# Three-layer feature-cross network over gathered embeddings with a dense top

A Trainium2 kernel in raw Bass, and a series of changes to it. Each change is traced through the code, then its result is given.

The kernel crosses 39 gathered 16-wide embeddings through three product layers for 512 samples and finishes with a small ReLU network. Four groups of 128 samples give 16 tiles of 512 columns, and each tile is a step of up to 18 items: layer-two items `L1` on the current tile, and items `A` and `B` that build layer one of the next. Per item the tensor engine replicates rows into a `rep` bank and the vector engine multiplies, except for `A`, which the scalar engine copies; per unit (`unit_of`) the scalar engine takes the F32R high part, gpsimd and vector take the low part, and the tensor engine contracts into `acc0` or `acc1`. The two `side` banks serve the transposes, the layer-three sums and the dense top, while sync copies rotated quadrants of `x1_rot`. Each engine runs its own program, and only counted semaphores order one against another.

## The inputs

The reference program's inputs, by name, type and shape:

~~~text
dense_ctx: float32 [512, 16]
ids: int32 [512, 39]
tbl_0: float32 [1250, 16]
tbl_1: float32 [12500, 16]
tbl_2: float32 [1250, 16]
tbl_3: float32 [1000, 16]
tbl_4: float32 [125000, 16]
tbl_5: float32 [1000, 16]
tbl_6: float32 [12500, 16]
tbl_7: float32 [12500, 16]
tbl_8: float32 [1000, 16]
tbl_9: float32 [1250, 16]
tbl_10: float32 [12500, 16]
tbl_11: float32 [1250, 16]
tbl_12: float32 [1000, 16]
tbl_13: float32 [1250, 16]
tbl_14: float32 [1000, 16]
tbl_15: float32 [1000, 16]
tbl_16: float32 [12500, 16]
tbl_17: float32 [1250, 16]
tbl_18: float32 [12500, 16]
tbl_19: float32 [1250, 16]
tbl_20: float32 [125000, 16]
tbl_21: float32 [1000, 16]
tbl_22: float32 [1000, 16]
tbl_23: float32 [12500, 16]
tbl_24: float32 [1000, 16]
tbl_25: float32 [1250, 16]
tbl_26: float32 [1250, 16]
tbl_27: float32 [1250, 16]
tbl_28: float32 [12500, 16]
tbl_29: float32 [12500, 16]
tbl_30: float32 [12500, 16]
tbl_31: float32 [125000, 16]
tbl_32: float32 [12500, 16]
tbl_33: float32 [12500, 16]
tbl_34: float32 [12500, 16]
tbl_35: float32 [125000, 16]
tbl_36: float32 [1000, 16]
tbl_37: float32 [125000, 16]
tbl_38: float32 [12500, 16]
W_top1: float32 [400, 512]
b_top1: float32 [512]
W_top2: float32 [512, 256]
b_top2: float32 [256]
W_top3: float32 [256, 1]
L0_rec_f0: float32 [1521, 128]
L0_rec_f1: float32 [4992, 128]
L0_rec_f2: float32 [4992, 128]
~~~

## The kernel

This version passes the check below.

~~~python
from contextlib import ExitStack
import numpy as np
import concourse.bass as bass
from concourse import mybir
F32 = mybir.dt.float32
F32R = mybir.dt.float32r
I32 = mybir.dt.int32
ALU = mybir.AluOpType
ACT = mybir.ActivationFunctionType
AX_X = mybir.AxisListType.X
B = 512
F = 39
D = 16
M = 128
P = 128
FEATURES = 3 * M + 16
H1, H2 = 512, 256
COLS = 512
BLK = 8
GROUPS = B // P
TPG = 4
TILES = GROUPS * TPG
NBLK = COLS // P
LO = 64
KX = LO + F
FG = 10
ROT = 4
C0 = 7
FS = F + 1
SEL_REP = 0
SEL_A = FG
SEL_B = FG + 1
NSEL = FG + 1 + C0
SEL_COLS = NSEL * P + FS
UNITS = FG + 2
SPLIT = 3
WHOLE0 = 3
ITEMS = FG + 1 + C0
AHEAD = 4
def items_of(step):
    cross = [("L1", g) for g in range(FG)]
    if step.place == TILES - 1:
        return cross
    if step.place < 0:
        return [None] * FG + [("A", 0)] + [("B", c) for c in range(C0)]
    first = L0_AT[step.q]
    return cross[:first] + [("A", 0)] + [("B", c) for c in range(C0)] + cross[first:]
def unit_of(step, k):
    items = items_of(step)
    kind, n = items[k]
    if kind == "B":
        at = items.index(("A", 0))
        return at + (0 if n <= WHOLE0 else 1)
    at = items.index(("A", 0)) if ("A", 0) in items else len(items)
    return k if k < at else k - ITEMS + UNITS
def splits_at(item):
    return item is not None and (item[0] == "L1" or item in (("B", 2), ("B", C0 - 1)))
def contracts_at(item):
    return item is not None and (item[0] == "L1" or item in (("B", WHOLE0), ("B", C0 - 1)))
class Step:
    def __init__(self, value, place, group):
        self.value, self.place, self.group = value, place, group
    @property
    def q(self):
        return self.place % TPG
    def back(self, n=1):
        return Step(self.value - n, self.place - n, None)
def units_through(step, u):
    return step.value * UNITS + (2 + u + 1)
def reps_through(step, k):
    return step.value * ITEMS + (1 + C0 + k + 1)
def products_through(step, k, part=1):
    count = {"L1": 2, "A": 0, "B": 1}
    names = items_of(step)[:k + 1]
    here = sum(count[it[0]] for it in names if it is not None)
    if names[-1] is not None and names[-1][0] == "L1" and part == 0:
        here -= 1
    if step.place < 0:
        return here
    return step.value * (2 * FG + C0) + (C0 + here)
def fields_before(q, u):
    order = (3, 0, 1, 2)
    return sum(sum(GATHER_AT[x]) for x in order[:order.index(q)]) + sum(GATHER_AT[q][:u])
def ring(u):
    return u % 3
def bank(k):
    return (1 + C0 + k) % 3
S_AT_LAST = (1, 2, 3, 4, 5)
L0_AT = (4, 4, 4, 4)
S_AT = {0: (1, 3, 4, 5, 6), 1: (1, 3, 5, 7, 9), 2: (1, 3, 5, 7, 9), 3: (1, 3, 5, 7, 9)}
L2_AT = (8, 10, 12)
TOP_AT = (14, 16, 17)
PREP_AT = (13, 13, 14, 15)
X0D_AT = (13, 14)
L2_CUT = (0, 13, 26, F)
DIAG_AT = {0: 13, 1: 13, 2: 13, 3: 13}
LAG = 2
X1_LAG = 1
WARM = (12, 9, 34)
GATHER_AT = {
    3: (0, 0, 1, 0, 2, 1, 1, 1, 1, 1, 1, 0),
    0: (1, 1, 1, 1, 2, 2, 1, 2, 2, 2, 2, 1),
    1: (0, 1, 1, 0, 1, 1, 1, 1, 0, 1, 1, 0),
    2: (0, 1, 0, 1, 1, 1, 0, 0, 0, 0, 0, 0),
}
LAST_GATHER = 2 * TPG - 2
def cross_network(nc, ids, tables, w0a, w0b, w1, w1_w, w2, wt1, bt1, wt2, bt2, wt3, dense_t, selectors, identity, mask8, out):
    with ExitStack() as ctx:
        def sb(name, shape, dt=F32):
            return ctx.enter_context(nc.sbuf_tensor(name, shape, dt))
        def ps(name, shape):
            return ctx.enter_context(nc.psum_tensor(name, shape, F32))
        def sem(name):
            return ctx.enter_context(nc.semaphore(name))
        w1_hi = sb("w1_hi", [P, FG * SPLIT, M], F32R)
        w1_lo = sb("w1_lo", [P, FG * SPLIT, M], F32R)
        w1_whole = sb("w1_whole", [P, FG, M])
        w0_hi = sb("w0_hi", [P, C0, M], F32R)
        w0_lo = sb("w0_lo", [P, C0, M], F32R)
        w0_whole = sb("w0_whole", [P, M])
        w2_sb = sb("w2_sb", [P, F, M])
        wt1_sb = sb("wt1_sb", [P, 4, H1])
        wt2_sb = sb("wt2_sb", [P, H1 // P, H2])
        wt3_sb = sb("wt3_sb", [P, H2 // P])
        bt1_sb = sb("bt1_sb", [P, H1 // P])
        bt2_sb = sb("bt2_sb", [P, H2 // P])
        sel = sb("sel", [KX, SEL_COLS], F32R)
        ident = sb("ident", [P, P])
        mask_sb = sb("mask_sb", [P, BLK])
        tick = sb("tick", [1, 1])
        ids_now = sb("ids_now", [P, F], I32)
        emb = sb("emb", [P, F, D])
        x0_cols = sb("x0_cols", [KX, TPG * COLS], F32R)
        x0_last = sb("x0_last", [KX, COLS], F32R)
        x0_three = sb("x0_three", [P, COLS])
        x0_rows = sb("x0_rows", [P, TPG * NBLK, FS])
        z = sb("z", [P, 2, SPLIT, COLS])
        z_whole = sb("z_whole", [P, 3, COLS])
        z_hi = sb("z_hi", [P, 3, SPLIT, COLS], F32R)
        z_lo = sb("z_lo", [P, 3, SPLIT, COLS], F32R)
        x1_rot = sb("x1_rot", [P, 2, ROT, COLS])
        x2_sb = sb("x2_sb", [P, COLS])
        x2_rows = sb("x2_rows", [P, NBLK, P])
        diag = sb("diag", [P, NBLK, BLK, FS])
        s_sb = sb("s_sb", [P, FS, P])
        r0_tile = sb("r0_tile", [P, 2, NBLK * BLK])
        r0_sb = sb("r0_sb", [P, P])
        r2_sb = sb("r2_sb", [P, P])
        dense_sb = sb("dense_sb", [16, P])
        h1_sb = x2_rows
        h2_sb = sb("h2_sb", [P, H2 // P, P])
        y_sb = sb("y_sb", [1, P])
        w1_raw = s_sb[:, 0:FG * SPLIT, :]
        zf = z[:, :, :, :].rearrange("p a b n -> p (a b n)")
        w0a_raw = x1_rot[:, 0, :, :].rearrange("p a n -> p (a n)")[:, 0:C0 * M].rearrange("p (c m) -> p c m", c=C0)
        w0b_raw = x1_rot[:, 0, :, :].rearrange("p a n -> p (a n)")[:, C0 * M:2 * C0 * M].rearrange("p (c m) -> p c m", c=C0)
        w0_raw = x1_rot[:, 1, :, :].rearrange("p a n -> p (a n)")[:, 0:C0 * M].rearrange("p (c m) -> p c m", c=C0)
        sel_raw = zf[0:KX, 0:SEL_COLS]
        rep = [ps(f"rep{i}", [P, COLS]) for i in range(3)]
        acc0 = ps("acc0", [P, COLS])
        acc1 = [ps(f"acc1_{i}", [P, COLS]) for i in range(2)]
        side = [ps("side_t", [P, COLS]), ps("side_s", [P, COLS])]
        ids_in = sem("ids_in")
        weights_in = sem("weights_in")
        w1_in = sem("w1_in")
        nearly = sem("nearly")
        top_in = sem("top_in")
        dense_in = sem("dense_in")
        blank = sem("blank")
        w0_sum = sem("w0_sum")
        w_hi_done = sem("w_hi_done")
        w_lo_done = sem("w_lo_done")
        gathered = sem("gathered")
        prep_t = sem("prep_t")
        cols_hi = sem("cols_hi")
        cols_lo = sem("cols_lo")
        rows_t = sem("rows_t")
        rows_in = sem("rows_in")
        last_in = sem("last_in")
        rep_ready = sem("rep_ready")
        three_in = sem("three_in")
        prod = sem("prod")
        hi_two = sem("hi_two")
        hi_third = sem("hi_third")
        lo_pool = sem("lo_pool")
        lo_dve = sem("lo_dve")
        unit_done = sem("unit_done")
        x1_in = sem("x1_in")
        x1_turned = sem("x1_turned")
        r0_done = sem("r0_done")
        r0_in = sem("r0_in")
        x2_in = sem("x2_in")
        x2_t = sem("x2_t")
        x2_rows_in = sem("x2_rows_in")
        diag_in = sem("diag_in")
        s_ready = sem("s_ready")
        s_in = sem("s_in")
        r2_ready = sem("r2_ready")
        r2_in = sem("r2_in")
        h1_ready = sem("h1_ready")
        h1_in = sem("h1_in")
        h2_ready = sem("h2_ready")
        h2_in = sem("h2_in")
        y_ready = sem("y_ready")
        y_in = sem("y_in")
        y_out = sem("y_out")
        def prep_bank(g, dq):
            first = isinstance(g, int) and g == 0
            return (side + acc1)[dq] if first else side[dq % 2]
        def turn_quadrants(eng, b, r):
            cut = P - 32 * r
            eng.dma_start(x1_rot[0:cut, b, r, :], x1_rot[32 * r:P, b, 0, :]).then_inc(x1_turned, 16)
            eng.dma_start(x1_rot[cut:P, b, r, :], x1_rot[0:32 * r, b, 0, :]).then_inc(x1_turned, 16)
        block = ctx.enter_context(nc.Block())
        def run_steps(eng, step_of):
            for n in range(TPG - 1):
                step_of(Step(n, n, 0))
            with eng.Fori(0, GROUPS - 2) as g:
                for n in range(TPG - 1, 2 * TPG - 1):
                    step_of(Step(g * TPG + n, n, g + n // TPG))
            for n in range(TILES - TPG - 1, TILES):
                step_of(Step(n, n, n // TPG))
        def wait_low(eng, step, u):
            eng.wait_ge(lo_pool, units_through(step, u))
            eng.wait_ge(lo_dve, units_through(step, u))
        @block.sync
        def _(sp):
            def turn_x1(value, b, rotations=range(1, ROT)):
                sp.wait_ge(x1_in, value + 1)
                for r in rotations:
                    turn_quadrants(sp, b, r)
            def store_y(g):
                sp.wait_ge(y_in, g + 1)
                sp.dma_start(out[bass.ds(g * P, P), :].rearrange("b o -> o b"), y_sb[:, :]).then_inc(y_out, 16)
            def load_dense(g):
                sp.dma_start(dense_sb[:, :], dense_t[:, bass.ds(g * P, P)]).then_inc(dense_in, 16)
            def load_ids(g):
                sp.dma_start(ids_now[:, :], ids[bass.ds(g * P, P), :]).then_inc(ids_in, 16)
            load_ids(0)
            sp.dma_start(sel_raw, selectors[0:KX, :]).then_inc(weights_in, 16)
            sp.dma_start(w0a_raw, w0a).then_inc(weights_in, 16)
            sp.dma_start(w0b_raw, w0b).then_inc(weights_in, 16)
            sp.dma_start(ident[:, :], identity).then_inc(weights_in, 16)
            sp.dma_start(mask_sb[:, :], mask8).then_inc(weights_in, 16)
            sp.dma_start(w1_raw, w1).then_inc(w1_in, 16)
            sp.dma_start(w1_whole[:, :, :], w1_w).then_inc(top_in, 16)
            sp.dma_start(w2_sb[:, :, :], w2).then_inc(top_in, 16)
            sp.dma_start(wt1_sb[:, 0:3, :], wt1[0:3 * P, :].rearrange("(c p) n -> p c n", p=P)).then_inc(top_in, 16)
            sp.dma_start(wt1_sb[0:16, 3, :], wt1[3 * P:FEATURES, :]).then_inc(top_in, 16)
            sp.dma_start(wt2_sb[:, :, :], wt2.rearrange("(c p) n -> p c n", p=P)).then_inc(top_in, 16)
            sp.dma_start(wt3_sb[:, :], wt3).then_inc(top_in, 16)
            sp.dma_start(bt1_sb[:, :], bt1).then_inc(top_in, 16)
            sp.dma_start(bt2_sb[:, :], bt2).then_inc(top_in, 16)
            load_dense(0)
            sp.wait_ge(gathered, 16 * F)
            load_ids(1)
            turn_x1(0, 0, (3, 2))
            def one_step(step):
                if step.q == 3 and step.place <= LAST_GATHER:
                    sp.wait_ge(gathered, step.group * (16 * F) + 32 * F)
                    load_ids(step.group + 2)
                if step.place < TILES - 1:
                    turn_x1(step.value + 1, (step.place + 1) % 2)
                if step.q == 0 and step.place > 0:
                    store_y(step.group - 1)
                    sp.wait_ge(y_out, step.group * 16)
                    load_dense(step.group)
            run_steps(sp, one_step)
            store_y(GROUPS - 1)
            sp.wait_ge(y_out, 16 * GROUPS)
        @block.gpsimd
        def _(pool):
            def gather(f):
                pool.indirect_dma_start(
                    out=emb[:, f, :], out_offset=None, in_=tables[f][:, :],
                    in_offset=bass.IndirectOffsetOnAxis(ap=ids_now[:, f:f + 1], axis=0),
                ).then_inc(gathered, 16)
            def low_part(step, u):
                pool.wait_ge(hi_two, units_through(step, u))
                if step.place >= 0 and not (step.place == 0 and u == 0):
                    pool.wait_ge(unit_done, units_through(step, u - 3))
                pool.tensor_tensor(z_lo[:, ring(u), 0:2, :], z[:, u % 2, 0:2, :], z_hi[:, ring(u), 0:2, :].bitcast(F32),
                                   ALU.subtract).then_inc(lo_pool, 1)
            def one_step(step):
                counts = GATHER_AT[step.q] if step.place <= LAST_GATHER else [0] * UNITS
                for u in range(FG if step.place == TILES - 1 else UNITS):
                    if counts[u] and step.q == 3 and not any(counts[:u]):
                        pool.wait_ge(prep_t, step.group * 4 + 8)
                        pool.wait_ge(ids_in, step.group * 16 + 48)
                    low_part(step, u)
                    for f in range(fields_before(step.q, u), fields_before(step.q, u + 1)):
                        if counts[u]:
                            gather(f)
            pool.wait_ge(ids_in, 16)
            for f in range(F):
                if f == F - 5:
                    pool.memset(tick[:, :], 0.0).then_inc(nearly, 1)
                gather(f)
            before = Step(-1, -1, -1)
            for u in range(FG, UNITS):
                low_part(before, u)
            pool.wait_ge(prep_t, 4)
            pool.wait_ge(ids_in, 32)
            for f in range(sum(GATHER_AT[3])):
                gather(f)
            run_steps(pool, one_step)
        def block_view(ap):
            return ap.rearrange("p (k d b) -> p d k b", d=D, b=BLK)
        @block.scalar
        def _(act):
            def copy(dst, src):
                return act.activation(dst, src, ACT.Copy)
            def columns_hi(g, dq):
                act.wait_ge(prep_t, g * 4 + (dq + 1))
                copy(block_view(x0_cols[0:F, :])[:, 4 * dq:4 * dq + 4],
                     prep_bank(g, dq)[0:F, :].rearrange("p (d k b) -> p d k b", d=4, b=BLK)).then_inc(cols_hi, 1)
            def rows(g, i):
                act.wait_ge(rows_t, g * 2 + (i + 1))
                copy(x0_rows[:, 8 * i:8 * i + 8, :],
                     side[i][:, 0:8 * FS].rearrange("p (k f) -> p k f", f=FS)).then_inc(rows_in, 1)
            def three(step, k):
                act.wait_ge(rep_ready, reps_through(step, k))
                if step.place >= 0:
                    prev = step.back()
                    act.wait_ge(prod, products_through(prev, items_of(prev).index(("B", C0 - 1))))
                copy(x0_three[:, :], rep[bank(k)][:, :]).then_inc(three_in, 1)
            def high_part(step, k):
                u = unit_of(step, k)
                act.wait_ge(prod, products_through(step, k))
                if step.place >= 0 and not (step.place == 0 and u == 0):
                    act.wait_ge(unit_done, units_through(step, u - 3))
                copy(z_hi[:, ring(u), 0:2, :], z[:, u % 2, 0:2, :]).then_inc(hi_two, 1)
                copy(z_hi[:, ring(u), 2, :], z[:, u % 2, 2, :]).then_inc(hi_third, 1)
            def x1_out(step, u):
                act.wait_ge(unit_done, units_through(step, u))
                if step.place >= 1:
                    act.wait_ge(prod, products_through(step.back(), ITEMS - 1))
                copy(x1_rot[:, (step.place + 1) % 2, 0, :], acc0[:, :]).then_inc(x1_in, 1)
            def x2_out(value, b):
                act.wait_ge(unit_done, value * UNITS + (2 + UNITS) if b is not None else 2 + UNITS * value + FG)
                if not (isinstance(value, int) and value == 0):
                    act.wait_ge(x2_t, value)
                copy(x2_sb[:, :], acc1[b if b is not None else value % 2][:, :]).then_inc(x2_in, 1)
            def x2_rows_out(value, after_top):
                act.wait_ge(x2_t, value + 1)
                if not (isinstance(value, int) and value == 0):
                    act.wait_ge(s_ready, value * NBLK)
                if after_top is not None:
                    act.wait_ge(h2_ready, after_top)
                copy(x2_rows[:, :, :], side[0][:, :].rearrange("p (k m) -> p k m", m=P)).then_inc(x2_rows_in, 1)
            def s_out(value, q, blk, groups_read):
                act.wait_ge(s_ready, value * NBLK + (blk + 1))
                if groups_read is not None:
                    act.wait_ge(r2_ready, groups_read)
                    act.wait_ge(h1_ready, groups_read)
                at = 32 * q + BLK * blk
                copy(s_sb[:, :, at:at + BLK],
                     side[(blk + 1) % 2][:, 0:BLK * FS].rearrange("p (b f) -> p f b", f=FS)).then_inc(s_in, 1)
            def r2_out(g):
                act.wait_ge(r2_ready, g + 1)
                copy(r2_sb[:, :], side[0][:, 0:P]).then_inc(r2_in, 1)
            def h1_out(g):
                act.wait_ge(h1_ready, g + 1)
                for c in range(H1 // P):
                    act.activation(h1_sb[:, c, :], side[1][:, c * P:(c + 1) * P], ACT.Relu,
                                   bias=bt1_sb[:, c:c + 1]).then_inc(h1_in, 1)
            def h2_out(g):
                act.wait_ge(h2_ready, g + 1)
                for c in range(H2 // P):
                    act.activation(h2_sb[:, c, :], side[0][:, c * P:(c + 1) * P], ACT.Relu,
                                   bias=bt2_sb[:, c:c + 1]).then_inc(h2_in, 1)
            def y_out_of(g):
                act.wait_ge(y_ready, g + 1)
                copy(y_sb[:, :], side[1][0:1, 0:P]).then_inc(y_in, 1)
            def one_step(step):
                items = items_of(step)
                last = len(items) - 1
                due = {k: [] for k in range(last + 1)}
                if step.place > 0:
                    tile, q = step.value - 1, (step.q - 1) % TPG
                    due[1].append(lambda: x2_out(tile, (step.place - 1) % 2))
                    at = S_AT_LAST if step.place == TILES - 1 else S_AT[step.q]
                    after_top = step.group if step.q == 1 and step.place > 1 else None
                    due[at[0] + LAG].append(lambda: x2_rows_out(tile, after_top))
                    for i in range(NBLK):
                        read = step.group if step.q == 1 and step.place > 1 else None
                        due[min(at[1 + i] + LAG, last)].append(lambda i=i, read=read: s_out(tile, q, i, read))
                if step.q == 0 and step.place > 0:
                    g = step.group - 1
                    due[L2_AT[-1] + LAG].append(lambda: r2_out(g))
                    due[min(TOP_AT[0] + LAG, last)].append(lambda: h1_out(g))
                    due[min(TOP_AT[1] + LAG, last)].append(lambda: h2_out(g))
                    due[min(TOP_AT[2] + LAG, last)].append(lambda: y_out_of(g))
                if step.q == 2 and step.place <= LAST_GATHER:
                    for dq in range(4):
                        due[PREP_AT[dq] + LAG].append(lambda dq=dq: columns_hi(step.group + 1, dq))
                if step.q == 3 and step.place < TILES - 1:
                    for i in range(2):
                        def rows_after_diag(i=i):
                            act.wait_ge(diag_in, step.value + 1)
                            rows(step.group + 1, i)
                        due[min(X0D_AT[i] + LAG, last)].append(rows_after_diag)
                if ("B", C0 - 1) in items:
                    k = items.index(("B", C0 - 1))
                    due[min(k + X1_LAG, last)].append(lambda k=k: x1_out(step, unit_of(step, k)))
                if step.q == 2:
                    act.wait_ge(rep_ready, reps_through(step.back(), 0))
                    act.wait_ge(cols_lo, step.group * 4 + 4)
                    act.wait_ge(cols_hi, step.group * 4 + 4)
                    copy(x0_last[:, :], x0_cols[:, 3 * COLS:4 * COLS]).then_inc(last_in, 1)
                for k, item in enumerate(items):
                    if item[0] == "A":
                        three(step, k)
                    if splits_at(item):
                        high_part(step, k)
                    for f in due[k]:
                        f()
                if step.q == 0 and step.place > 0:
                    act.wait_ge(h1_ready, step.group)
                act.wait_ge(r0_done, step.value + 1)
                copy(r0_sb[:, 32 * step.q:32 * step.q + 32], r0_tile[:, step.place % 2, :]).then_inc(r0_in, 1)
            act.wait_ge(weights_in, 80)
            copy(sel[:, :], sel_raw).then_inc(w_hi_done, 1)
            act.wait_ge(w0_sum, 1)
            copy(w0_hi[:, :, :], w0_raw).then_inc(w_hi_done, 1)
            act.wait_ge(w1_in, 16)
            copy(w1_hi[:, :, :], w1_raw).then_inc(w_hi_done, 1)
            act.wait_ge(blank, 1)
            for dq in range(4):
                columns_hi(0, dq)
            before = Step(-1, -1, -1)
            for k, item in enumerate(items_of(before)):
                if item == ("A", 0):
                    three(before, k)
                    for i in range(2):
                        rows(0, i)
                elif splits_at(item):
                    high_part(before, k)
            act.wait_ge(w_lo_done, 1)
            x1_out(before, UNITS - 1)
            act.wait_ge(x1_in, 1)
            turn_quadrants(act, 0, 1)
            run_steps(act, one_step)
            x2_out(TILES - 1, None)
            x2_rows_out(TILES - 1, None)
            for i in range(NBLK):
                s_out(TILES - 1, TPG - 1, i, None)
            r2_out(GROUPS - 1)
            h1_out(GROUPS - 1)
            h2_out(GROUPS - 1)
            y_out_of(GROUPS - 1)
        @block.vector
        def _(dve):
            def columns_lo(g, dq):
                dve.wait_ge(cols_hi, g * 4 + (dq + 1))
                d = slice(4 * dq, 4 * dq + 4)
                dve.tensor_tensor(block_view(x0_cols[LO:LO + F, :])[:, d],
                                  prep_bank(g, dq)[0:F, :].rearrange("p (d k b) -> p d k b", d=4, b=BLK),
                                  block_view(x0_cols[0:F, :].bitcast(F32))[:, d], ALU.subtract).then_inc(cols_lo, 1)
            def product(step, k):
                kind, n = items_of(step)[k]
                u = unit_of(step, k)
                b = bank(k)
                dve.wait_ge(rep_ready, reps_through(step, k))
                free_whole = step.place >= 0 and not (step.place == 0 and u == 0)
                if kind == "L1":
                    if n == 0:
                        dve.wait_ge(x1_turned, step.value * 96 + 96)
                    x1 = x1_rot[:, step.place % 2, :, :]
                    if free_whole:
                        dve.wait_ge(unit_done, units_through(step, u - 3))
                    dve.tensor_tensor(z_whole[:, ring(u), :], rep[b][:, :], x1[:, SPLIT, :], ALU.mult).then_inc(prod, 1)
                    wait_low(dve, step, u - 2)
                    dve.tensor_tensor(z[:, u % 2, :, :], rep[b][:, None, :].to_broadcast([P, SPLIT, COLS]),
                                      x1[:, 0:SPLIT, :], ALU.mult).then_inc(prod, 1)
                else:
                    if n == 0:
                        dve.wait_ge(three_in, step.value + 2)
                    if n == WHOLE0:
                        if free_whole:
                            dve.wait_ge(unit_done, units_through(step, u - 3))
                        dst = z_whole[:, ring(u), :]
                    else:
                        i = n if n < WHOLE0 else n - WHOLE0 - 1
                        if i == 0 and step.place >= 0:
                            wait_low(dve, step, u - 2)
                        dst = z[:, u % 2, i, :]
                    dve.tensor_tensor(dst, rep[b][:, :], x0_three[:, :], ALU.mult).then_inc(prod, 1)
            def low_part(step, u):
                dve.wait_ge(hi_third, units_through(step, u))
                if step.place >= 0 and not (step.place == 0 and u == 0):
                    dve.wait_ge(unit_done, units_through(step, u - 3))
                dve.tensor_tensor(z_lo[:, ring(u), 2, :], z[:, u % 2, 2, :], z_hi[:, ring(u), 2, :].bitcast(F32),
                                  ALU.subtract).then_inc(lo_dve, 1)
            def spread_rows(step):
                dve.wait_ge(rows_in, step.group * 2 + 2)
                if step.place > 0:
                    dve.wait_ge(s_ready, step.value * NBLK)
                q = step.q
                dve.tensor_tensor(diag[:, :, :, :],
                                  x0_rows[:, 4 * q:4 * q + 4, None, :].to_broadcast([P, NBLK, BLK, FS]),
                                  mask_sb[:, None, :, None].to_broadcast([P, NBLK, BLK, FS]),
                                  ALU.mult).then_inc(diag_in, 1)
            def sum_x1(step):
                dve.wait_ge(x1_in, step.value + 2)
                if step.place >= 1:
                    dve.wait_ge(r0_in, step.value)
                b = (step.place + 1) % 2
                dve.tensor_reduce(r0_tile[:, b, :].rearrange("p (k b) -> p k b", b=BLK),
                                  x1_rot[:, b, 0, :].rearrange("p (k d b) -> p k b d", d=D, b=BLK),
                                  AX_X, ALU.add).then_inc(r0_done, 1)
            def one_step(step):
                items = items_of(step)
                last = len(items) - 1
                due = {k: [] for k in range(last + 1)}
                due[min(DIAG_AT[step.q], last)].append(lambda: spread_rows(step))
                if step.q == 2 and step.place <= LAST_GATHER:
                    for dq in range(4):
                        due[min(PREP_AT[dq] + LAG + 1, last)].append(lambda dq=dq: columns_lo(step.group + 1, dq))
                if ("B", C0 - 1) in items:
                    due[min(items.index(("B", C0 - 1)) + 5, last)].append(lambda: sum_x1(step))
                for k, item in enumerate(items):
                    if item[0] != "A":
                        product(step, k)
                    if k > 0 and splits_at(items[k - 1]):
                        low_part(step, unit_of(step, k - 1))
                    elif k == 0 and step.place > 0:
                        low_part(step, -1)
                    for f in due[k]:
                        f()
            dve.memset(x0_cols[32:LO, :].bitcast(F32), 1.0).then_inc(blank, 1)
            dve.wait_ge(weights_in, 80)
            dve.tensor_tensor(w0_raw, w0a_raw, w0b_raw, ALU.add).then_inc(w0_sum, 1)
            dve.tensor_tensor(w0_whole[:, :], w0a_raw[:, WHOLE0, :], w0b_raw[:, WHOLE0, :], ALU.add).then_inc(w0_sum, 1)
            dve.wait_ge(w_hi_done, 2)
            dve.tensor_tensor(w0_lo[:, :, :], w0_raw, w0_hi[:, :, :].bitcast(F32), ALU.subtract).then_inc(w_lo_done, 1)
            dve.wait_ge(w_hi_done, 3)
            dve.tensor_tensor(w1_lo[:, :, :], w1_raw, w1_hi[:, :, :].bitcast(F32),
                              ALU.subtract).then_inc(w_lo_done, 1)
            for dq in range(4):
                columns_lo(0, dq)
            before = Step(-1, -1, -1)
            for k, item in enumerate(items_of(before)):
                if item is not None and item[0] == "B":
                    product(before, k)
            for u in range(FG, UNITS):
                low_part(before, u)
            sum_x1(before)
            run_steps(dve, one_step)
            low_part(Step(TILES - 1, TILES - 1, None), FG - 1)
        @block.tensor
        def _(pe):
            def columns_t(g, dq):
                for i in range(4):
                    mm = pe.matmul(prep_bank(g, dq)[0:F, i * P:(i + 1) * P], emb[:, :, 4 * dq + i], ident[:, :],
                                   start=True, stop=True)
                mm.then_inc(prep_t, 1)
            def rows_of(g, i):
                pe.wait_ge(cols_hi, g * 4 + 4)
                pe.wait_ge(cols_lo, g * 4 + 4)
                for k in range(8):
                    at = (8 * i + k) * P
                    mm = pe.matmul(side[i][:, k * FS:(k + 1) * FS], x0_cols[:, at:at + P], sel[:, NSEL * P:SEL_COLS],
                                   start=True, stop=True)
                mm.then_inc(rows_t, 1)
            def replicate(step, k):
                n_items = len(items_of(step))
                if k >= n_items:
                    if step.place == TILES - 1:
                        return
                    step = Step(step.value + 1, step.place + 1, None)
                    k -= n_items
                kind, n = items_of(step)[k]
                prev, j = (step, k - 3) if k >= 3 else (step.back(), k - 3 + ITEMS)
                old = items_of(prev)[j]
                if old is not None:
                    if old[0] == "A":
                        pe.wait_ge(three_in, prev.value + 2)
                    else:
                        pe.wait_ge(prod, products_through(prev, j))
                q = step.q if kind == "L1" else (step.q + 1) % TPG
                if kind == "A" and q == 0:
                    pe.wait_ge(cols_hi, step.group * 4 + 8)
                    pe.wait_ge(cols_lo, step.group * 4 + 8)
                cols = x0_last[:, :] if kind == "L1" and q == 3 else x0_cols[:, q * COLS:(q + 1) * COLS]
                which = {"L1": SEL_REP + n, "A": SEL_A, "B": SEL_B + n}[kind]
                pe.matmul(rep[bank(k)][:, :], sel[:, which * P:(which + 1) * P], cols,
                          start=True, stop=True).then_inc(rep_ready, 1)
            def contract(step, k, between=lambda: None):
                kind, n = items_of(step)[k]
                u = unit_of(step, k)
                s = ring(u)
                whole = True
                if kind == "L1":
                    acc, hi, lo, chunks = acc1[step.place % 2], w1_hi, w1_lo, range(SPLIT * n, SPLIT * n + SPLIT)
                    opens, closes, w_whole = n == 0, n == FG - 1, w1_whole[:, n, :]
                    if opens and step.place >= 2:
                        pe.wait_ge(x2_in, step.value - 1)
                else:
                    acc, hi, lo, chunks = acc0, w0_hi, w0_lo, (0, 1, 2) if n == WHOLE0 else (4, 5, 6)
                    opens, closes, w_whole = n == WHOLE0, n != WHOLE0, w0_whole[:, :]
                    whole = n == WHOLE0
                    if opens and step.place >= 0:
                        pe.wait_ge(x1_in, step.value + 1)
                if whole:
                    pe.wait_ge(prod, products_through(step, k, 0))
                    pe.matmul(acc[:, :], w_whole, z_whole[:, s, :], start=opens, stop=False)
                pe.wait_ge(hi_two, units_through(step, u))
                for i, c in enumerate(chunks):
                    if i == 2:
                        pe.wait_ge(hi_third, units_through(step, u))
                    pe.matmul(acc[:, :], hi[:, c, :], z_hi[:, s, i, :], start=False, stop=False)
                    pe.matmul(acc[:, :], lo[:, c, :], z_hi[:, s, i, :], start=False, stop=False)
                between()
                wait_low(pe, step, u)
                for i, c in enumerate(chunks):
                    mm = pe.matmul(acc[:, :], hi[:, c, :], z_lo[:, s, i, :], start=False,
                                   stop=closes and i == SPLIT - 1)
                mm.then_inc(unit_done, 1)
            def x2_transpose(value):
                pe.wait_ge(x2_in, value + 1)
                for i in range(NBLK):
                    mm = pe.transpose(side[0][:, i * P:(i + 1) * P], x2_sb[:, i * P:(i + 1) * P], ident[:, :])
                mm.then_inc(x2_t, 1)
            def s_block(value, i):
                if i == 0:
                    pe.wait_ge(x2_rows_in, value + 1)
                    pe.wait_ge(diag_in, value + 1)
                elif i > 1:
                    pe.wait_ge(s_in, value * NBLK + (i - 1))
                pe.matmul(side[(i + 1) % 2][:, 0:BLK * FS], x2_rows[:, i, :], diag[:, i, :, :].rearrange("p b f -> p (b f)"),
                          start=True, stop=True).then_inc(s_ready, 1)
            def layer2(g, i):
                if i == 0:
                    pe.wait_ge(s_in, g * (TPG * NBLK) + TPG * NBLK)
                    pe.wait_ge(top_in, 128)
                for f in range(L2_CUT[i], L2_CUT[i + 1]):
                    mm = pe.matmul(side[0][:, 0:P], w2_sb[:, f, :], s_sb[:, f, :], start=f == 0, stop=f == F - 1)
                if i == 2:
                    mm.then_inc(r2_ready, 1)
            def top1(g):
                pe.wait_ge(r2_in, g + 1)
                pe.wait_ge(r0_in, g * TPG + TPG)
                pe.wait_ge(dense_in, g * 16 + 16)
                for c in range(H1 // P):
                    cut = slice(c * P, (c + 1) * P)
                    for i, x in enumerate((r0_sb[:, :], s_sb[:, F, :], r2_sb[:, :])):
                        pe.matmul(side[1][:, cut], wt1_sb[:, i, cut], x, start=i == 0, stop=False)
                    mm = pe.matmul(side[1][:, cut], wt1_sb[0:16, 3, cut], dense_sb[:, :], start=False, stop=True)
                mm.then_inc(h1_ready, 1)
            def top2(g):
                pe.wait_ge(h1_in, g * 4 + 4)
                for c in range(H2 // P):
                    cut = slice(c * P, (c + 1) * P)
                    for i in range(H1 // P):
                        mm = pe.matmul(side[0][:, cut], wt2_sb[:, i, cut], h1_sb[:, i, :], start=i == 0, stop=i == 3)
                mm.then_inc(h2_ready, 1)
            def top3(g):
                pe.wait_ge(h2_in, g * 2 + 2)
                for i in range(H2 // P):
                    mm = pe.matmul(side[1][0:1, 0:P], wt3_sb[:, i:i + 1], h2_sb[:, i, :], start=i == 0, stop=i == 1)
                mm.then_inc(y_ready, 1)
            def one_step(step):
                items = items_of(step)
                jobs = {k: [] for k in range(len(items))}
                if step.q == 2:
                    jobs[len(items) - AHEAD - 1].append(lambda: pe.wait_ge(last_in, step.group + 1))
                if step.q == 2 and step.place <= LAST_GATHER:
                    g = step.group + 1
                    def prepare(dq):
                        if dq == 0:
                            pe.wait_ge(gathered, g * (16 * F) + 16 * F)
                        if dq < 2:
                            pe.wait_ge(s_in, step.value * NBLK)
                        else:
                            pe.wait_ge(cols_lo, g * 4 + (dq - 1))
                        columns_t(g, dq)
                    for dq in range(4):
                        jobs[PREP_AT[dq]].append(lambda dq=dq: prepare(dq))
                if step.q == 3 and step.place < TILES - 1:
                    g = step.group + 1
                    def tile_rows(i):
                        pe.wait_ge(s_in, step.value * NBLK)
                        rows_of(g, i)
                    for i in range(2):
                        jobs[X0D_AT[i]].append(lambda i=i: tile_rows(i))
                if step.place > 0:
                    tile = step.value - 1
                    at = S_AT_LAST if step.place == TILES - 1 else S_AT[step.q]
                    def turn():
                        if step.q == 3 and step.place < TILES - 1:
                            pe.wait_ge(cols_lo, step.group * 4 + 7)
                        elif step.q == 1 and step.place > 1:
                            pe.wait_ge(h2_in, step.group * 2)
                        elif step.q == 0:
                            pe.wait_ge(rows_in, step.group * 2 + 2)
                        elif step.place > 1:
                            pe.wait_ge(s_in, tile * NBLK)
                        x2_transpose(tile)
                    def first_block():
                        if step.q == 3 and step.place < TILES - 1:
                            pe.wait_ge(cols_lo, step.group * 4 + 8)
                        elif step.q == 1 and step.place > 1:
                            pe.wait_ge(y_in, step.group)
                        s_block(tile, 0)
                    jobs[at[0]].append(turn)
                    jobs[at[1]].append(first_block)
                    for i in range(1, NBLK):
                        jobs[at[1 + i]].append(lambda i=i: s_block(tile, i))
                if step.q == 0 and step.place > 0:
                    g0 = step.group - 1
                    for i in range(3):
                        jobs[L2_AT[i]].append(lambda i=i: layer2(g0, i))
                    for k, f in zip(TOP_AT, (top1, top2, top3)):
                        jobs[k].append(lambda f=f: f(g0))
                for k, item in enumerate(items):
                    if contracts_at(item):
                        contract(step, k, lambda: replicate(step, k + AHEAD))
                    else:
                        replicate(step, k + AHEAD)
                    for job in jobs[k]:
                        job()
            def keep_warm(n):
                for _ in range(n):
                    pe.matmul(acc0[:, :], sel[:, 0:P], sel[:, P:P + COLS], start=True, stop=True)
            pe.wait_ge(weights_in, 80)
            pe.wait_ge(w_hi_done, 2)
            pe.wait_ge(nearly, 1)
            keep_warm(WARM[0])
            pe.wait_ge(gathered, 16 * F)
            for dq in range(4):
                columns_t(0, dq)
            keep_warm(WARM[1])
            pe.wait_ge(cols_lo, 4)
            before = Step(-1, -1, -1)
            for k in range(FG, FG + 3):
                replicate(before, k)
            rows_of(0, 0)
            rows_of(0, 1)
            replicate(before, FG + 3)
            pe.wait_ge(w_lo_done, 2)
            pe.wait_ge(w0_sum, 2)
            pe.wait_ge(top_in, 128)
            for k in range(FG, ITEMS):
                if k + AHEAD < ITEMS + 3:
                    replicate(before, k + AHEAD)
                if contracts_at(items_of(before)[k]):
                    contract(before, k)
            pe.wait_ge(x1_in, 1)
            keep_warm(WARM[2])
            replicate(before, ITEMS + 3)
            run_steps(pe, one_step)
            pe.wait_ge(s_in, (TILES - 1) * NBLK)
            x2_transpose(TILES - 1)
            for i in range(NBLK):
                s_block(TILES - 1, i)
            for i in range(3):
                layer2(GROUPS - 1, i)
            top1(GROUPS - 1)
            top2(GROUPS - 1)
            top3(GROUPS - 1)
def selector_matrices():
    s = np.zeros((F + 1, SEL_COLS), np.float32)
    for g in range(FG):
        for j in range(4):
            if 4 * g + j < F:
                s[4 * g + j, (SEL_REP + g) * P + 32 * j:(SEL_REP + g) * P + 32 * j + 32] = 1.0
    for r in range(3):
        for f in range(F):
            s[f, SEL_A * P + F * r + f] = 1.0
    for c in range(C0):
        for r in range(3):
            if 3 * c + r <= F // 2:
                for f in range(F):
                    s[(f + 3 * c + r) % F, (SEL_B + c) * P + F * r + f] = 1.0
    for f in range(FS):
        s[f, NSEL * P + f] = 1.0
    full = np.zeros((P, SEL_COLS), np.float32)
    full[0:F + 1] = s
    full[LO:LO + F] = s[0:F]
    return full
def kernel(**inputs):
    import concourse.bacc as bacc
    from concourse.bass_utils import run_bass_kernel_spmd
    f0 = np.asarray(inputs["L0_rec_f0"]).reshape(F, F, M)
    f1 = np.asarray(inputs["L0_rec_f1"]).reshape(F, M, M)
    f2 = np.asarray(inputs["L0_rec_f2"]).reshape(F, M, M)
    w0a = np.zeros((P, C0, M), np.float32)
    w0b = np.zeros((P, C0, M), np.float32)
    for c in range(C0):
        for r in range(3):
            shift = 3 * c + r
            if shift <= F // 2:
                f = np.arange(F)
                w0a[F * r:F * r + F, c] = f0[f, (f + shift) % F]
                if shift:
                    w0b[F * r:F * r + F, c] = f0[(f + shift) % F, f]
    w1 = np.zeros((P, FG * SPLIT, M), np.float32)
    w1_w = np.zeros((P, FG, M), np.float32)
    for g in range(FG):
        for j in range(4):
            if 4 * g + j < F:
                for r in range(ROT):
                    at = 32 * ((j + r) % 4)
                    dst = w1[:, SPLIT * g + r] if r < SPLIT else w1_w[:, g]
                    dst[32 * j:32 * j + 32] = f1[4 * g + j, at:at + 32]
    position = np.arange(P)
    mask8 = (position[:, None] % BLK == np.arange(BLK)[None, :]).astype(np.float32)
    arrays = {
        "ids": np.asarray(inputs["ids"]),
        **{f"tbl_{f}": np.asarray(inputs[f"tbl_{f}"]) for f in range(F)},
        "w0a": w0a, "w0b": w0b, "w1": w1, "w1_w": w1_w,
        "w2": np.ascontiguousarray(f2.transpose(1, 0, 2)),
        "W_top1": np.asarray(inputs["W_top1"]),
        "b_top1": np.ascontiguousarray(np.asarray(inputs["b_top1"]).reshape(H1 // P, P).T),
        "W_top2": np.asarray(inputs["W_top2"]),
        "b_top2": np.ascontiguousarray(np.asarray(inputs["b_top2"]).reshape(H2 // P, P).T),
        "W_top3": np.ascontiguousarray(np.asarray(inputs["W_top3"]).reshape(H2 // P, P).T),
        "dense_t": np.ascontiguousarray(np.asarray(inputs["dense_ctx"]).T),
        "selectors": selector_matrices(),
        "identity": np.eye(P, dtype=np.float32),
        "mask8": mask8,
    }
    nc = bacc.Bacc("TRN2", target_bir_lowering=False, num_devices=1)
    ap = {name: nc.dram_tensor(f"in_{name}_dram", a.shape, mybir.dt.from_np(a.dtype), kind="ExternalInput").ap()
          for name, a in arrays.items()}
    y = nc.dram_tensor("out_0_dram", (B, 1), F32, kind="ExternalOutput").ap()
    cross_network(nc, ap["ids"], [ap[f"tbl_{f}"] for f in range(F)], ap["w0a"], ap["w0b"], ap["w1"], ap["w1_w"], ap["w2"],
                  ap["W_top1"], ap["b_top1"], ap["W_top2"], ap["b_top2"], ap["W_top3"], ap["dense_t"],
                  ap["selectors"], ap["identity"], ap["mask8"], y)
    r = run_bass_kernel_spmd(nc, [{f"in_{name}_dram": a for name, a in arrays.items()}], core_ids=[0])
    return r.results[0]["out_0_dram"]
~~~

## The check

Each version is built for the chip and then run in the instruction-level simulator with its race detector on. The run must end, and the outputs must be finite and agree with the reference within bounds. A version can fail by a data race (a PSUM bank conflict among them), a semaphore race, a deadlock, NaN or inf, wrong values, a read of memory that it has not written, or a refusal by the build. The simulator fills memory that was never written with NaN and refuses most reads of bytes that still belong to an earlier tile.

## Change 1, to the kernel above

~~~diff
--- before.py
+++ after.py
@@ -96,7 +96,7 @@
 DIAG_AT = {0: 13, 1: 13, 2: 13, 3: 13}
 LAG = 2
 X1_LAG = 1
-WARM = (12, 9, 34)
+WARM = (12, 12, 18)
 GATHER_AT = {
     3: (0, 0, 1, 0, 2, 1, 1, 1, 1, 1, 1, 0),
     0: (1, 1, 1, 1, 2, 2, 1, 2, 2, 2, 2, 1),
@@ -432,14 +432,10 @@
             for k, item in enumerate(items_of(before)):
                 if item == ("A", 0):
                     three(before, k)
-                    for i in range(2):
-                        rows(0, i)
                 elif splits_at(item):
                     high_part(before, k)
             act.wait_ge(w_lo_done, 1)
             x1_out(before, UNITS - 1)
-            act.wait_ge(x1_in, 1)
-            turn_quadrants(act, 0, 1)
             run_steps(act, one_step)
             x2_out(TILES - 1, None)
             x2_rows_out(TILES - 1, None)
~~~

The change edits `WARM` and removes from the scalar engine's prologue the two `rows(0, i)` calls, the wait on `x1_in`, and `turn_quadrants(act, 0, 1)`. Two things are to be checked: whether `x0_rows` is filled and `rows_in` reaches 2 before the first `spread_rows`, and whether `x1_turned` reaches 96 with every rotation in `x1_rot` written before the first `L1` product.

The only `rows` calls left are in `one_step` at `q` 3, behind `act.wait_ge(diag_in, step.value + 1)`, which is `diag_in` 4 at step 3. `diag_in` rises only in `spread_rows`, and at step 0 that waits for `rows_in` 2. Nothing fills `x0_rows` for group 0, so `rows_in` stays 0 and this is already a circle, standing at item 13 of step 0.

Sync's `turn_x1(0, 0, (3, 2))` issues two rotations of two copies, 4 × 16 = 64. Rotation 1 has no writer. The vector engine's first `L1` product waits for `x1_turned` at 96, at item 0, so it stops here before item 13.

More increments need `turn_x1(1, 1)`, which waits for `x1_in` 2. That comes from `x1_out` of step 0, which needs step 0's products. `prod` stays at 7. `high_part` awaits `prod` 9, and so does `replicate(before, ITEMS + 3)`, which reuses item 0's bank; gpsimd awaits `hi_two` 3. The circle is closed.

Verdict: it deadlocks.

Result: the version deadlocked.

~~~text
DeadlockException: Deadlock detected!
simulate(): machine quiescent with 29 timeline(s) still parked — deadlock:
  core 0 I-1166: parked on SemWait { wait: SyncWait { sync_type: semaphore, id: 119, ant_name: Some("prod"), wait_mode: sem_ge_imm, wait_value: Some(9), wait_reg: None }, receive_overhead_ns: 8 }
  core 0 I-1167: parked on DeviceAcquire { device: Engine { engine: Activation, component: WAIT_STAGE }, role: OTHER, parts: DeviceParts { mask: 65535, mode: 0 } }
  core 0 I-1169: parked on DeviceAcquire { device: Engine { engine: Activation, component: WAIT_STAGE }, role: OTHER, parts: DeviceParts { mask: 65535, mode: 0 } }
  core 0 I-2443: parked on SemWait { wait: SyncWait { sync_type: semaphore, id: 126, ant_name: Some("x1_turned"), wait_mode: sem_ge_imm, wait_value: Some(96), wait_reg: None }, receive_overhead_ns: 7 }
[cut]
~~~

## Change 2, to the kernel above

~~~diff
--- before.py
+++ after.py
@@ -96,7 +96,7 @@
 DIAG_AT = {0: 13, 1: 13, 2: 13, 3: 13}
 LAG = 2
 X1_LAG = 1
-WARM = (12, 9, 34)
+WARM = (12, 4, 18)
 GATHER_AT = {
     3: (0, 0, 1, 0, 2, 1, 1, 1, 1, 1, 1, 0),
     0: (1, 1, 1, 1, 2, 2, 1, 2, 2, 2, 2, 1),
@@ -428,12 +428,12 @@
             act.wait_ge(blank, 1)
             for dq in range(4):
                 columns_hi(0, dq)
+            for i in range(2):
+                rows(0, i)
             before = Step(-1, -1, -1)
             for k, item in enumerate(items_of(before)):
                 if item == ("A", 0):
                     three(before, k)
-                    for i in range(2):
-                        rows(0, i)
                 elif splits_at(item):
                     high_part(before, k)
             act.wait_ge(w_lo_done, 1)
@@ -516,7 +516,7 @@
                 due[min(DIAG_AT[step.q], last)].append(lambda: spread_rows(step))
                 if step.q == 2 and step.place <= LAST_GATHER:
                     for dq in range(4):
-                        due[min(PREP_AT[dq] + LAG + 1, last)].append(lambda dq=dq: columns_lo(step.group + 1, dq))
+                        due[PREP_AT[dq] + LAG].append(lambda dq=dq: columns_lo(step.group + 1, dq))
                 if ("B", C0 - 1) in items:
                     due[min(items.index(("B", C0 - 1)) + 5, last)].append(lambda: sum_x1(step))
                 for k, item in enumerate(items):
@@ -722,7 +722,7 @@
                         job()
             def keep_warm(n):
                 for _ in range(n):
-                    pe.matmul(acc0[:, :], sel[:, 0:P], sel[:, P:P + COLS], start=True, stop=True)
+                    pe.matmul(acc1[1][:, :], sel[:, 0:P], sel[:, P:P + COLS], start=True, stop=True)
             pe.wait_ge(weights_in, 80)
             pe.wait_ge(w_hi_done, 2)
             pe.wait_ge(nearly, 1)
@@ -730,7 +730,6 @@
             pe.wait_ge(gathered, 16 * F)
             for dq in range(4):
                 columns_t(0, dq)
-            keep_warm(WARM[1])
             pe.wait_ge(cols_lo, 4)
             before = Step(-1, -1, -1)
             for k in range(FG, FG + 3):
@@ -745,8 +744,7 @@
                 if k + AHEAD < ITEMS + 3:
                     replicate(before, k + AHEAD)
                 if contracts_at(items_of(before)[k]):
-                    contract(before, k)
-            pe.wait_ge(x1_in, 1)
+                    contract(before, k, lambda: keep_warm(WARM[1]))
             keep_warm(WARM[2])
             replicate(before, ITEMS + 3)
             run_steps(pe, one_step)
~~~

The change moves the `rows(0, i)` calls before `three`, points `keep_warm` at `acc1[1]`, runs it inside the prologue's `contract`, drops a wait on `x1_in`, and moves the steady-state `columns_lo` calls for `dq` 0 to 2 one item earlier. Two things are to be checked: whether `acc1[1]` holds nothing still needed whenever `keep_warm` writes it, and whether `acc0` is not reopened before `x1_out` has read it.

`keep_warm(WARM[0])` writes `acc1[1]` before anything is stored there, and `columns_t(0, 3)` then overwrites it with `start=True`. The Trainium skill's TensorE page says matmuls start and complete in program order. `pe.wait_ge(cols_lo, 4)` passes only after `columns_lo(0, 3)`, which awaited `cols_hi` 4, so both readers of the bank are done. The 4 matmuls inside each of two prologue contractions and the 18 after them follow that wait. The bank's next user, step 1, begins with `start=opens`.

`x1_out(before, UNITS - 1)` reads `acc0` after `unit_done` 2. The next writer of `acc0` is item 8 of step 0, `("B", 3)`, behind `pe.wait_ge(x1_in, step.value + 1)`, count 1, which that copy raises. The dropped wait guarded nothing else.

`rows` awaits `rows_t` 1 and 2. Both precede `replicate(before, FG + 3)`, the first prologue replicate to await `three_in`. `columns_lo` at items 15, 15, 16, 17 matches `columns_hi`, whose preceding `high_part` needs products already issued and `unit_done` of units 6 to 8, whose `contract` calls come before `prepare(2)`, the first tensor wait on these `cols_lo` counts.

Verdict: it passes the check.

Result: the version passed the check.

## Change 3, on top of change 2

~~~diff
--- before.py
+++ after.py
@@ -516,7 +516,7 @@
                 due[min(DIAG_AT[step.q], last)].append(lambda: spread_rows(step))
                 if step.q == 2 and step.place <= LAST_GATHER:
                     for dq in range(4):
-                        due[PREP_AT[dq] + LAG].append(lambda dq=dq: columns_lo(step.group + 1, dq))
+                        due[min(PREP_AT[dq] + LAG + 1, last)].append(lambda dq=dq: columns_lo(step.group + 1, dq))
                 if ("B", C0 - 1) in items:
                     due[min(items.index(("B", C0 - 1)) + 5, last)].append(lambda: sum_x1(step))
                 for k, item in enumerate(items):
~~~

The change schedules the steady-state `columns_lo` calls one item later, at `PREP_AT[dq] + LAG + 1` clamped to `last`. Two things are to be checked: whether `prepare` can get each `cols_lo` count it awaits without holding up an item the vector engine needs first, and whether each `side` bank stays unwritten until `columns_lo` has read it.

`columns_lo` stands at items 16, 16, 17, 17 of a `q` 2 step, and `columns_hi` at 15, 15, 16, 17. `prepare(2)` at tensor item 14 awaits one more `cols_lo` and `prepare(3)` at item 15 awaits two; both come at vector item 16. Getting there takes `rep_ready` for item 16, issued at tensor item 12, `unit_done` of unit 7 from `contract` of item 13, and `prep_t` from the two `prepare` calls at item 13. Vector item 17 needs unit 8, which `contract` of item 14 delivers ahead of `prepare(2)`. No wait points back.

`prepare(2)` refills `side[0]` and `prepare(3)` refills `side[1]` only after those counts, so `columns_lo` has read `dq` 0 and 1. The next writers are in the `q` 3 step. `turn` awaits `step.group * 4 + 7` before `side[0]`, and `first_block` awaits `step.group * 4 + 8` before `side[1]`. With `g = step.group + 1` these are the counts after `dq` 2 and `dq` 3, so each bank is read before it is written.

Verdict: it passes the check.

Result: the version passed the check.

## Change 4, on top of change 2

~~~diff
--- before.py
+++ after.py
@@ -96,7 +96,6 @@
 DIAG_AT = {0: 13, 1: 13, 2: 13, 3: 13}
 LAG = 2
 X1_LAG = 1
-WARM = (12, 4, 18)
 GATHER_AT = {
     3: (0, 0, 1, 0, 2, 1, 1, 1, 1, 1, 1, 0),
     0: (1, 1, 1, 1, 2, 2, 1, 2, 2, 2, 2, 1),
@@ -127,7 +126,6 @@
         sel = sb("sel", [KX, SEL_COLS], F32R)
         ident = sb("ident", [P, P])
         mask_sb = sb("mask_sb", [P, BLK])
-        tick = sb("tick", [1, 1])
         ids_now = sb("ids_now", [P, F], I32)
         emb = sb("emb", [P, F, D])
         x0_cols = sb("x0_cols", [KX, TPG * COLS], F32R)
@@ -163,7 +161,6 @@
         ids_in = sem("ids_in")
         weights_in = sem("weights_in")
         w1_in = sem("w1_in")
-        nearly = sem("nearly")
         top_in = sem("top_in")
         dense_in = sem("dense_in")
         blank = sem("blank")
@@ -254,7 +251,7 @@
             load_dense(0)
             sp.wait_ge(gathered, 16 * F)
             load_ids(1)
-            turn_x1(0, 0, (3, 2))
+            turn_x1(0, 0)
             def one_step(step):
                 if step.q == 3 and step.place <= LAST_GATHER:
                     sp.wait_ge(gathered, step.group * (16 * F) + 32 * F)
@@ -293,8 +290,6 @@
                             gather(f)
             pool.wait_ge(ids_in, 16)
             for f in range(F):
-                if f == F - 5:
-                    pool.memset(tick[:, :], 0.0).then_inc(nearly, 1)
                 gather(f)
             before = Step(-1, -1, -1)
             for u in range(FG, UNITS):
@@ -313,7 +308,7 @@
             def columns_hi(g, dq):
                 act.wait_ge(prep_t, g * 4 + (dq + 1))
                 copy(block_view(x0_cols[0:F, :])[:, 4 * dq:4 * dq + 4],
-                     prep_bank(g, dq)[0:F, :].rearrange("p (d k b) -> p d k b", d=4, b=BLK)).then_inc(cols_hi, 1)
+                     side[dq % 2][0:F, :].rearrange("p (d k b) -> p d k b", d=4, b=BLK)).then_inc(cols_hi, 1)
             def rows(g, i):
                 act.wait_ge(rows_t, g * 2 + (i + 1))
                 copy(x0_rows[:, 8 * i:8 * i + 8, :],
@@ -438,8 +433,6 @@
                     high_part(before, k)
             act.wait_ge(w_lo_done, 1)
             x1_out(before, UNITS - 1)
-            act.wait_ge(x1_in, 1)
-            turn_quadrants(act, 0, 1)
             run_steps(act, one_step)
             x2_out(TILES - 1, None)
             x2_rows_out(TILES - 1, None)
@@ -455,7 +448,7 @@
                 dve.wait_ge(cols_hi, g * 4 + (dq + 1))
                 d = slice(4 * dq, 4 * dq + 4)
                 dve.tensor_tensor(block_view(x0_cols[LO:LO + F, :])[:, d],
-                                  prep_bank(g, dq)[0:F, :].rearrange("p (d k b) -> p d k b", d=4, b=BLK),
+                                  side[dq % 2][0:F, :].rearrange("p (d k b) -> p d k b", d=4, b=BLK),
                                   block_view(x0_cols[0:F, :].bitcast(F32))[:, d], ALU.subtract).then_inc(cols_lo, 1)
             def product(step, k):
                 kind, n = items_of(step)[k]
@@ -543,8 +536,8 @@
             for k, item in enumerate(items_of(before)):
                 if item is not None and item[0] == "B":
                     product(before, k)
-            for u in range(FG, UNITS):
-                low_part(before, u)
+                if splits_at(item):
+                    low_part(before, unit_of(before, k))
             sum_x1(before)
             run_steps(dve, one_step)
             low_part(Step(TILES - 1, TILES - 1, None), FG - 1)
@@ -552,7 +545,7 @@
         def _(pe):
             def columns_t(g, dq):
                 for i in range(4):
-                    mm = pe.matmul(prep_bank(g, dq)[0:F, i * P:(i + 1) * P], emb[:, :, 4 * dq + i], ident[:, :],
+                    mm = pe.matmul(side[dq % 2][0:F, i * P:(i + 1) * P], emb[:, :, 4 * dq + i], ident[:, :],
                                    start=True, stop=True)
                 mm.then_inc(prep_t, 1)
             def rows_of(g, i):
@@ -720,23 +713,19 @@
                         replicate(step, k + AHEAD)
                     for job in jobs[k]:
                         job()
-            def keep_warm(n):
-                for _ in range(n):
-                    pe.matmul(acc1[1][:, :], sel[:, 0:P], sel[:, P:P + COLS], start=True, stop=True)
             pe.wait_ge(weights_in, 80)
-            pe.wait_ge(w_hi_done, 2)
-            pe.wait_ge(nearly, 1)
-            keep_warm(WARM[0])
             pe.wait_ge(gathered, 16 * F)
             for dq in range(4):
+                if dq > 1:
+                    pe.wait_ge(cols_lo, dq - 1)
                 columns_t(0, dq)
             pe.wait_ge(cols_lo, 4)
-            before = Step(-1, -1, -1)
-            for k in range(FG, FG + 3):
-                replicate(before, k)
+            pe.wait_ge(w_hi_done, 2)
             rows_of(0, 0)
             rows_of(0, 1)
-            replicate(before, FG + 3)
+            before = Step(-1, -1, -1)
+            for k in range(FG, FG + AHEAD):
+                replicate(before, k)
             pe.wait_ge(w_lo_done, 2)
             pe.wait_ge(w0_sum, 2)
             pe.wait_ge(top_in, 128)
@@ -744,8 +733,7 @@
                 if k + AHEAD < ITEMS + 3:
                     replicate(before, k + AHEAD)
                 if contracts_at(items_of(before)[k]):
-                    contract(before, k, lambda: keep_warm(WARM[1]))
-            keep_warm(WARM[2])
+                    contract(before, k)
             replicate(before, ITEMS + 3)
             run_steps(pe, one_step)
             pe.wait_ge(s_in, (TILES - 1) * NBLK)
~~~

The change removes `keep_warm` and `nearly`, prepares every group through `side[dq % 2]`, issues the first tile's rotations from sync alone, and interleaves the prologue's `low_part` calls with its products. Two things are to be checked: whether `columns_hi` and `columns_lo` have read each `side` bank before `columns_t` refills it, and whether `hi_third` can reach the count each interleaved `low_part` awaits.

`columns_t` fills `side[0]` and `side[1]` for `dq` 0 and 1. Before `dq` 2 and 3 the tensor engine runs `pe.wait_ge(cols_lo, dq - 1)`, counts 1 and 2. `columns_lo(0, dq)` raises `cols_lo` after reading its bank and itself awaits `cols_hi` at `dq + 1`, so `columns_hi` has read that bank too. `columns_hi` waits only for its own `prep_t` and `columns_lo` only for that `cols_hi`, so neither waits for a later refill. `pe.wait_ge(cols_lo, 4)` holds back `rows_of`, the next writer of both banks.

`splits_at` is true for `("B", 2)` and `("B", 6)`, units 10 and 11, so the interleaved `low_part` calls await `hi_third` 1 and 2. The scalar engine's `high_part` awaits `prod` 3 and 7, products the vector engine issued just before, and with place -1 it awaits no `unit_done`. Both counts arrive.

`turn_x1(0, 0)` issues 3 × 2 copies, 96 increments, the count the first `L1` product awaits. The scalar engine's `turn_quadrants` call is gone, so each rotation has one writer. No line still waits on `nearly` or calls `keep_warm`.

Verdict: it passes the check.

Result: the version passed the check.

## Change 5, on top of change 3

~~~diff
--- before.py
+++ after.py
@@ -127,7 +127,6 @@
         sel = sb("sel", [KX, SEL_COLS], F32R)
         ident = sb("ident", [P, P])
         mask_sb = sb("mask_sb", [P, BLK])
-        tick = sb("tick", [1, 1])
         ids_now = sb("ids_now", [P, F], I32)
         emb = sb("emb", [P, F, D])
         x0_cols = sb("x0_cols", [KX, TPG * COLS], F32R)
@@ -163,7 +162,6 @@
         ids_in = sem("ids_in")
         weights_in = sem("weights_in")
         w1_in = sem("w1_in")
-        nearly = sem("nearly")
         top_in = sem("top_in")
         dense_in = sem("dense_in")
         blank = sem("blank")
@@ -293,8 +291,6 @@
                             gather(f)
             pool.wait_ge(ids_in, 16)
             for f in range(F):
-                if f == F - 5:
-                    pool.memset(tick[:, :], 0.0).then_inc(nearly, 1)
                 gather(f)
             before = Step(-1, -1, -1)
             for u in range(FG, UNITS):
@@ -725,7 +721,7 @@
                     pe.matmul(acc1[1][:, :], sel[:, 0:P], sel[:, P:P + COLS], start=True, stop=True)
             pe.wait_ge(weights_in, 80)
             pe.wait_ge(w_hi_done, 2)
-            pe.wait_ge(nearly, 1)
+            pe.wait_ge(gathered, 16 * (F - 5))
             keep_warm(WARM[0])
             pe.wait_ge(gathered, 16 * F)
             for dq in range(4):
~~~

The change removes `tick`, `nearly` and the gpsimd `memset`, and makes the tensor engine wait for `gathered` at `16 * (F - 5)` before its first `keep_warm`. Two things are to be checked: whether a wait on `gathered` at that count is well ordered while later gathers raise the same semaphore, and whether `keep_warm(WARM[0])` touches only data and banks ready without any particular gather.

The first group's 39 gathers leave gpsimd back to back, with nothing between `gather(f)` calls, and each adds 16 to `gathered`, 624 in all. `pe.wait_ge(gathered, 16 * (F - 5))` asks for 544 while all of them can be in flight. The Trainium skill's DMA page says the 16 engines of a transfer finish independently and only its full 16 means its data landed. The count can thus come from 34 finished gathers of any choice, or from 39 unfinished ones. No semaphore orders those increments against this wait, and the race detector refuses a wait that can be met in several ways.

`keep_warm(WARM[0])` reads only `sel`, ready after `pe.wait_ge(w_hi_done, 2)`, and writes `acc1[1]`, which holds nothing yet. `pe.wait_ge(gathered, 16 * F)` still stands before `columns_t` reads `emb`, and gpsimd starts the next group's gathers only after `prep_t` 4. A chip would compute the same values, so the fault lies in the semaphore rule alone, at the 544 wait.

Verdict: it fails with a semaphore race.

Result: the version failed with a semaphore race.

~~~text
SemaphoreRace: PE (I-4242) waits for semaphore $109 gathered >= 544, which can be met by Pool (I-211) (incremented it to 16), Pool (I-214) (incremented it to 32), Pool (I-217) (incremented it to 48), Pool (I-220) (incremented it to 64), Pool (I-223) (incremented it to 80), Pool (I-226) (incremented it to 96), Pool (I-229) (incremented it to 112), Pool (I-232) (incremented it to 128), Pool (I-235) (incremented it to 144), Pool (I-238) (incremented it to 160), Pool (I-241) (incremented it to 176), Pool (I-244) (incremented it to 192), Pool (I-247) (incremented it to 208), Pool (I-250) (incremented it to 224), Pool (I-253) (incremented it to 240), Pool (I-256) (incremented it to 256), Pool (I-259) (incremented it to 272), Pool (I-262) (incremented it to 288), Pool (I-265) (incremented it to 304), Pool (I-268) (incremented it to 320), Pool (I-271) (incremented it to 336), Pool (I-274) (incremented it to 352), Pool (I-277) (incremented it to 368), Pool (I-280) (incremented it to 384), Pool (I-283) (incremented it to 400), Pool (I-286) (incremented it to 416), Pool (I-289) (incremented it to 432), Pool (I-292) (incremented it to 448), Pool (I-295) (incremented it to 464), Pool (I-298) (incremented it to 480), Pool (I-301) (incremented it to 496), Pool (I-304) (incremented it to 512), P [cut]
~~~
